# A change to a kernel

A Trainium2 kernel in raw Bass. Each change is traced through the code before it is run; then its result is given, and at the end why.

## The inputs

From the reference program:

~~~python
kernel_name = 'mk_adj_resnorm_d1_adj_r2_406f9f'
_drawn_inputs = setup_inputs
def setup_inputs(seed: int=0):
    np.random.seed(seed)
    _w = jnp.asarray
    def _rec_inputs():
        import jax
        import jax.numpy as jnp
        _gk = jax.random.key(seed)
        x = -0.0001538 + 1 * jax.random.normal(jax.random.fold_in(_gk, 1), (32, 256, 384), jnp.float32)
        _a = jax.random.bernoulli(jax.random.fold_in(_gk, 2), 0.0078125, (32, 256, 256))
        _af = _a.astype(jnp.float32)
        _af = _af * jax.random.uniform(jax.random.fold_in(_gk, 3), (32, 256, 256), jnp.float32, 0.05, 0.999992)
        adj = _af
        return (x, adj)
    x, adj = _rec_inputs()
    def _L0_gnn_setup():
        import jax, jax.numpy as jnp
        import numpy as np
        B, N, D, H = (8, 512, 384, 12)
        HD = D // H
        def _split_heads(x):
            b, n, _ = x.shape
            return x.reshape(b, n, H, HD).transpose(0, 2, 1, 3)
        key = jax.random.key(seed)
        ks = jax.random.split(key, 10)
        input_graph = jax.random.normal(ks[0], (B, N, D), dtype=jnp.float32)
        u = jax.random.uniform(ks[1], (B, N, N), dtype=jnp.float32)
        keep = jax.random.uniform(ks[2], (B, N, N)) < 0.15
        adj = jnp.where(keep, u, 0.0)
        s = 1.0 / np.sqrt(D)
        Wq = jax.random.normal(ks[3], (D, D), dtype=jnp.float32) * s
        bq = jnp.zeros((D,), dtype=jnp.float32)
        Wk = jax.random.normal(ks[4], (D, D), dtype=jnp.float32) * s
        bk = jnp.zeros((D,), dtype=jnp.float32)
        Wv = jax.random.normal(ks[5], (D, D), dtype=jnp.float32) * s
        bv = jnp.zeros((D,), dtype=jnp.float32)
        beta = jnp.asarray(0.1, dtype=jnp.float32)
        return {'input_graph': input_graph, 'adj': adj, 'Wq': Wq, 'bq': bq, 'Wk': Wk, 'bk': bk, 'Wv': Wv, 'bv': bv, 'beta': beta}
    _L0_gnn_all = _L0_gnn_setup()
    _L0_gnn_in = {k: v for k, v in _L0_gnn_all.items() if k in ('Wq', 'bq', 'Wk', 'bk', 'Wv', 'bv', 'beta')}
    del _L0_gnn_all
    return {'x': x, 'adj': adj, 'L0_gnn_Wq': _L0_gnn_in['Wq'], 'L0_gnn_bq': _L0_gnn_in['bq'], 'L0_gnn_Wk': _L0_gnn_in['Wk'], 'L0_gnn_bk': _L0_gnn_in['bk'], 'L0_gnn_Wv': _L0_gnn_in['Wv'], 'L0_gnn_bv': _L0_gnn_in['bv'], 'L0_gnn_beta': _L0_gnn_in['beta']}
def setup_inputs(seed=0):
    import zlib
    import numpy as np
    out = dict(_drawn_inputs(seed))
    spreads = {'L0_gnn_bq': (0.0, 0.322), 'L0_gnn_bk': (0.0, 0.8), 'L0_gnn_bv': (0.0, 0.1)}
    factors = {}
    for name, (base, spread) in spreads.items():
        noise = np.random.default_rng([zlib.crc32(name.encode()), seed]).standard_normal(out[name].shape)
        drawn = base * np.exp(spread * noise) if base else spread * noise
        out[name] = jnp.asarray(drawn.astype(out[name].dtype))
    for name, factor in factors.items():
        out[name] = (out[name] * factor).astype(out[name].dtype)
    return out
~~~

## The kernel

This version passes the check below. Lines that stand in the diff are not repeated here, as marked.

~~~python
from contextlib import ExitStack
import concourse.bass as bass
from concourse import mybir
F32 = mybir.dt.float32
F32R = mybir.dt.float32r
I32 = mybir.dt.int32
ALU = mybir.AluOpType
ACT = mybir.ActivationFunctionType
P = 128
MASKED = -9.0e15
BIG = 3.0e38
EPS = 1e-5
RSQRT_SEED = 0x5F3759DF
NEWTON = 3
DMA = 16
def graph_attention_program(nc, x, adj, wq, bq, wk, bk, wv, bv, beta, out):
    B, N, D = x.shape
    HD = 32
    H = D // HD
    T = N // P
    C = D // P
# ... lines 22 to 56 stand in the diff
        act_taken.append(act_taken[-1] + (kind in ACT_JOBS))
        dve_taken.append(dve_taken[-1] + (kind in DVE_JOBS))
    x_v = x.rearrange("b (t p) d -> b p t d", p=P)
    adj_v = adj.rearrange("b (t p) k -> b p t k", p=P)
    out_v = out.rearrange("b (t p) d -> b p t d", p=P)
    ctx = ExitStack()
    with ctx:
        def sb(name, shape, dt=F32):
# ... lines 65 to 93 stand in the diff
        stats = sb("stats", [P, T, 6])
        mean_var = sb("mean_var", [P, T, 2])
        var_eps = sb("var_eps", [P, T])
        half_bits = sb("half_bits", [P, T], I32)
        rstd = sb("rstd", [P, T])
        nt_a = sb("nt_a", [P, T])
# ... lines 100 to 106 stand in the diff
        last_var, last_rstd, last_a, last_b, last_c, last_shift = (
            sb(f"last_{name}", [P, T]) for name in ("var", "rstd", "a", "b", "c", "shift"))
        o_sb = sb("o_sb", [P, 2, T, D])
        def bank(name):
            return ctx.enter_context(nc.psum_tensor(name, [P, 512], F32))
        s_bank = [bank(f"s_bank{j}") for j in range(J)]
        t_bank = [bank(f"t_bank{n}") for n in range(NT)]
        j_bank = [bank(f"j_bank{n}") for n in range(NJ)]
# ... lines 115 to 121 stand in the diff
        ident_ready = sem("ident_ready")
        bias_scaled = sem("bias_scaled")
        w_high_ready = sem("w_high_ready")
        w_low_ready = sem("w_low_ready")
        job_ready = sem("job_ready")
        taken_a = sem("taken_a")
        taken_v = sem("taken_v")
        scores_ready = sem("scores_ready")
        max_ready = sem("max_ready")
        exp_ready = sem("exp_ready")
# ... lines 132 to 137 stand in the diff
        bias_ready = sem("bias_ready")
        res_ready = sem("res_ready")
        y_ready = sem("y_ready")
        stats_ready = sem("stats_ready")
        moments_ready = sem("moments_ready")
        var_ready = sem("var_ready")
        half_ready = sem("half_ready")
        chain = sem("chain")
        normed = sem("normed")
        last_chain = sem("last_chain")
        last_normed = sem("last_normed")
        passed_v, passed_p = sem("passed_v"), sem("passed_p")
        def wait(eng, s, value):
            if value > 0:
                eng.wait_ge(s, value)
        def wait_taken(eng, r):
            wait(eng, taken_a, act_taken[r + 1])
# ... lines 155 to 175 stand in the diff
            load_adj(0)
# ... lines 177 to 192 stand in the diff
            sp.wait_ge(out_done[0], DMA * (B // 2))
            sp.wait_ge(out_done[1], DMA * (B // 2 - 1 + T))
        @block.tensor
        def _(pe):
            def project(kind, a, n, b):
                if a == 0 and kind in "QKV" and n == 0:
                    pe.wait_ge(w_high_ready, 1 + "QKV".index(kind))
                wait(pe, taken_v, dve_taken[place["X", C - 1, n] + 1])
                q = "QKV".index(kind)
                m = 0
                for wp, xp in ((w_high, xt_high), (w_high, xt_low), (w_low, xt_high)):
                    if wp is w_low and n == 0:
                        pe.wait_ge(w_low_ready, 1 + q)
                    for c in range(C):
                        if kind == "V":
                            mm = pe.matmul(b[:, 0:D], xp[:, n % 2, c, a * P:(a + 1) * P], wp[:, q, c, :],
                                           start=(m == 0), stop=(m == 3 * C - 1))
                        else:
                            mm = pe.matmul(b[:, 0:N], wp[:, q, c, a * P:(a + 1) * P], xp[:, n % 2, c, :],
                                           start=(m == 0), stop=(m == 3 * C - 1))
                        m += 1
# ... lines 214 to 237 stand in the diff
                r = place[job]
                b = j_bank[r % NJ]
                if r >= NJ:
                    wait_taken(pe, r - NJ)
                if kind == "X":
                    mm = turn_x(a, n, b)
                elif kind == "O":
                    mm = values(a, n, b)
                elif kind == "G":
                    mm = turn_heads(a, n, b)
                else:
                    mm = project(kind, a, n, b)
                mm.then_inc(job_ready, 1)
            def scores(n, g):
                wait_taken(pe, place["K", g, n])
                wait(pe, max_ready, T * (H * n + J * g))
                for t in range(T):
                    for j in range(J):
                        rows = slice(HD * j, HD * (j + 1))
                        mm = pe.matmul(s_bank[j][:, t * N:(t + 1) * N], qk[rows, n % 2, 0, g, t * P:(t + 1) * P],
                                       qk[rows, n % 2, 1, g, :], start=True, stop=True)
# ... lines 259 to 268 stand in the diff
                                          probs[:, (T * s + t) % (T * NX), k * P:(k + 1) * P], ident[:, :])
                mm.then_inc(turned, 1)
            pe.wait_ge(ident_ready, 1)
            for job in first_jobs:
                run(job)
            scores(0, 0)
            for job in second_jobs:
# ... lines 276 to 282 stand in the diff
                        if h < H - J:
                            scores(n, h // J + 1)
                        elif n + 1 < B:
                            scores(n + 1, 0)
            for job in last_jobs:
                run(job)
        @block.scalar
# ... lines 290 to 296 stand in the diff
                                         ACT.Exp, bias=neg_max[:, n % 2, t, h:h + 1], scale=-1.0,
                                         accum_out=row_sum[:, n % 2, t, h:h + 1]).then_inc(exp_ready, 1)
            def take(job):
                kind, a, n = job
                if kind not in ACT_JOBS:
                    return
                b = j_bank[place[job] % NJ]
                wait_job(act, job)
# ... lines 305 to 321 stand in the diff
                nc.scalar.activation(w_high[:, n, :, :], w_raw[:, n, :, :], ACT.Identity,
                                     scale=scale if n == 0 else 1.0).then_inc(w_high_ready, 1)
            with nc.allow_non_contiguous_dma("a few small biases"):
                for n, b in enumerate((bq, bk)):
                    act.dma_start(qk_bias[:, n, :], b.rearrange("(g p) -> p g", p=P)).then_inc(qk_bias_in, DMA)
                act.dma_start(beta_col[:, :], beta.to_broadcast([P, 1])).then_inc(small_in, DMA)
                act.dma_start(bv_row[:, :], bv.rearrange("(a d) -> a d", a=1).to_broadcast([P, D])).then_inc(small_in, DMA)
            for job in first_jobs[:C]:
                take(job)
            weights_high(0)
            act.wait_ge(bias_scaled, 1)
            take(first_jobs[C])
            weights_high(1)
            for job in first_jobs[C + 1:]:
                take(job)
            weights_high(2)
            for h in range(2):
                exps(h)
            for job in second_jobs:
                take(job)
            for n in range(B):
                for h in range(H):
# ... lines 344 to 354 stand in the diff
                dve.sem_inc(passed_v, 1)
            def maxima(s):
                n, h = s // H, s % H
                dve.wait_ge(scores_ready, s + 1)
                if h == 0:
                    dve.wait_ge(bias_ready, n + 1)
                for t in range(T):
                    wait(dve, exp_ready, T * (s - NH) + t + 1)
                    take_wait()
                    nc.vector.tensor_tensor_reduce(
                        neg_scores[:, (T * s + t) % (T * NH), :], s_bank[h % J][:, t * N:(t + 1) * N],
                        bias_sb[:, n % 2, t, :], -1.0, BIG, ALU.add, ALU.min,
                        neg_max[:, n % 2, t, h:h + 1]).then_inc(max_ready, 1)
            def take(job):
                kind, a, n = job
                if kind not in DVE_JOBS:
                    return
                b = j_bank[place[job] % NJ]
                if kind == "K":
                    wait_job(dve, job)
                    ins = nc.vector.tensor_scalar(qk[:, n % 2, 1, a, :], b[:, 0:N], qk_bias[:, 1, a:a + 1], None, ALU.add)
                elif kind == "X":
                    dve.wait_ge(taken_a, act_taken[place[job] + 1])
                    ins = nc.vector.tensor_tensor(xt_low[:, n % 2, a, :], b[:, 0:N], xt_high[:, n % 2, a, :].bitcast(F32),
                                                  ALU.subtract)
# ... lines 380 to 406 stand in the diff
                    dve.wait_ge(y_ready, n + 1)
                nc.vector.bn_stats(stats[:, t, :], y_sb[:, t, :]).then_inc(stats_ready, 1)
            def gather_moments(n):
                wait(dve, normed, T * n)
                for t in range(T):
                    dve.wait_ge(stats_ready, T * n + t + 1)
                    take_wait()
                    nc.vector.bn_aggr(mean_var[:, t, :], stats[:, t, :]).then_inc(moments_ready, 1)
            def seed(n):
                dve.wait_ge(var_ready, n + 1)
                nc.vector.tensor_scalar(half_bits[:, :], var_eps[:, :].bitcast(I32), 1, None,
                                        ALU.logical_shift_right).then_inc(half_ready, 1)
            def norm_last():
                step = [0]
                def link(ins):
                    step[0] += 1
                    ins.then_inc(last_chain, 1)
                    dve.wait_ge(last_chain, step[0])
# ... lines 425 to 431 stand in the diff
                        ins.then_inc(last_chain, 1)
                        step[0] += 1
                link(ins)
                for t in range(T):
                    ins = nc.vector.bn_aggr(last_mean_var[:, t, :], last_stats[:, t, :])
                    if t < T - 1:
                        ins.then_inc(last_chain, 1)
                        step[0] += 1
                link(ins)
                link(nc.vector.tensor_scalar(last_var[:, :], last_mean_var[:, :, 1], 1.0, EPS, ALU.mult, ALU.add))
                link(nc.vector.tensor_scalar(last_half[:, :], last_var[:, :].bitcast(I32), 1, None,
                                             ALU.logical_shift_right))
                link(nc.vector.tensor_scalar(last_rstd[:, :].bitcast(I32), last_half[:, :], -1.0, float(RSQRT_SEED),
                                             ALU.mult, ALU.add))
                for _ in range(NEWTON):
                    link(nc.vector.tensor_tensor(last_a[:, :], last_rstd[:, :], last_rstd[:, :], ALU.mult))
                    link(nc.vector.tensor_tensor(last_b[:, :], last_a[:, :], last_var[:, :], ALU.mult))
                    link(nc.vector.tensor_scalar(last_c[:, :], last_b[:, :], -0.5, 1.5, ALU.mult, ALU.add))
                    link(nc.vector.tensor_tensor(last_rstd[:, :], last_rstd[:, :], last_c[:, :], ALU.mult))
                link(nc.vector.tensor_tensor(last_shift[:, :], last_mean_var[:, :, 0], last_rstd[:, :], ALU.mult))
                dve.wait_ge(out_done[1], DMA * (B // 2 - 1))
                take_wait()
                for t in range(T):
                    nc.vector.tensor_scalar(o_sb[:, 1, t, :], last_y[:, t, :], last_rstd[:, t:t + 1],
                                            last_shift[:, t:t + 1], ALU.mult, ALU.subtract).then_inc(last_normed, 1)
            def weights_low(n):
                dve.wait_ge(w_high_ready, n + 1)
                if n == 0:
                    ins = nc.vector.scalar_tensor_tensor(w_low[:, n, :, :], w_raw[:, n, :, :], scale,
                                                         w_high[:, n, :, :].bitcast(F32), ALU.mult, ALU.subtract)
                else:
                    ins = nc.vector.tensor_tensor(w_low[:, n, :, :], w_raw[:, n, :, :], w_high[:, n, :, :].bitcast(F32),
                                                  ALU.subtract)
                ins.then_inc(w_low_ready, 1)
            for job in first_jobs[:C]:
                take(job)
            dve.wait_ge(qk_bias_in, 2 * DMA)
            nc.vector.tensor_scalar(qk_bias[:, 0, :], qk_bias[:, 0, :], scale, None, ALU.mult).then_inc(bias_scaled, 1)
            weights_low(0)
            edges(0)
            weights_low(1)
            for job in first_jobs[C:]:
                take(job)
            maxima(0)
# ... lines 476 to 484 stand in the diff
                for h in range(H):
# ... lines 486 to 492 stand in the diff
                            if ahead < B * H:
                                maxima(ahead)
                    if h == 0 and n + 1 < B:
                        edges(n + 1)
                    if h % J == 0:
                        if h > 0:
# ... lines 499 to 514 stand in the diff
            def take_wait():
                pool.sem_inc(passed_p, 1)
            nc.gpsimd.memset(ident[:, :], 0.0).then_inc(ident_zero, 1)
            pool.wait_ge(ident_zero, 1)
            nc.gpsimd.affine_select(out=ident[:, :], in_=ident[:, :], compare_op=ALU.not_equal, fill=1.0, base=0,
                                    pattern=[[-1, P]], channel_multiplier=1).then_inc(ident_ready, 1)
            pool.wait_ge(small_in, 2 * DMA)
            def bias(n):
                pool.wait_ge(adj_in[n % 2], (n // 2 + 1) * DMA)
                wait(pool, bias_ready, n)
                take_wait()
                nc.gpsimd.tensor_scalar(adj_beta[:, :, :], adj_sb[:, n % 2, :, :], 0.0, beta_col[:, 0:1],
# ... lines 527 to 545 stand in the diff
                    step[0] += 1
                    ins.then_inc(chain, 1)
                    pool.wait_ge(chain, CHAIN * n + step[0])
                    take_wait()
                pool.wait_ge(moments_ready, T * (n + 1))
                take_wait()
                nc.gpsimd.tensor_scalar(var_eps[:, :], mean_var[:, :, 1], 1.0, EPS, ALU.mult, ALU.add).then_inc(var_ready, 1)
                pool.wait_ge(var_ready, n + 1)
                pool.wait_ge(half_ready, n + 1)
                take_wait()
                link(nc.gpsimd.tensor_scalar(rstd[:, :].bitcast(I32), half_bits[:, :], -1.0, float(RSQRT_SEED),
                                             ALU.mult, ALU.add))
                for _ in range(NEWTON):
                    link(nc.gpsimd.tensor_tensor(nt_a[:, :], rstd[:, :], rstd[:, :], ALU.mult))
                    link(nc.gpsimd.tensor_tensor(nt_b[:, :], nt_a[:, :], var_eps[:, :], ALU.mult))
                    link(nc.gpsimd.tensor_scalar(nt_c[:, :], nt_b[:, :], -0.5, 1.5, ALU.mult, ALU.add))
                    link(nc.gpsimd.tensor_tensor(rstd[:, :], rstd[:, :], nt_c[:, :], ALU.mult))
                link(nc.gpsimd.tensor_tensor(shift[:, :], mean_var[:, :, 0], rstd[:, :], ALU.mult))
                assert step[0] == CHAIN
                wait(pool, out_done[n % 2], (n // 2) * DMA)
                take_wait()
                for t in range(T):
                    nc.gpsimd.tensor_scalar(o_sb[:, n % 2, t, :], y_sb[:, t, :], rstd[:, t:t + 1], shift[:, t:t + 1],
                                            ALU.mult, ALU.subtract).then_inc(normed, 1)
            bias(0)
            residual(0)
# ... lines 572 to 583 stand in the diff
    import concourse.bacc as _bacc
    from concourse import mybir as _mybir
    from concourse.bass_utils import run_bass_kernel_spmd as _run
    nc = _bacc.Bacc("TRN2", target_bir_lowering=False, num_devices=1)
    arrays, args = {}, []
    for name in _INS:
        a = _np.ascontiguousarray(inputs[name])
        if a.ndim == 0 or name.endswith("beta"):
            a = a.reshape(1, 1)
        arrays[f"in_{name}_dram"] = a
        args.append(nc.dram_tensor(f"in_{name}_dram", a.shape, _mybir.dt.from_np(a.dtype), kind="ExternalInput").ap())
    shape = inputs["x"].shape
    args.append(nc.dram_tensor("out_0_dram", shape, _mybir.dt.float32, kind="ExternalOutput").ap())
    graph_attention_program(nc, *args)
    r = _run(nc, [arrays], core_ids=[0])
    return r.results[0]["out_0_dram"]
~~~

## The check

Each version is built for the chip and then run in the instruction-level simulator with its race detector on. The run must end, and the outputs must be finite and agree with the reference within bounds. A version can fail by a data race, a semaphore race, a deadlock, NaN or inf, wrong values, a read of memory that it has not written, or a refusal by the build. The simulator fills memory that was never written with NaN and refuses most reads of bytes that still belong to an earlier tile.

## Change 1, to the kernel above

~~~diff
--- before.py
+++ after.py
@@ -22,35 +22,57 @@
     G = D // P
     J = P // HD
     NH = 4
-    NX = 8
+    NX = 6
+    XB = 5
+    HV = 8
     NT = 2
     NJ = 2
-    NP = 8
+    NP = 6
     CHAIN = 4 * NEWTON + 2
     scale = float(HD) ** -0.5
+    def by_blocks(n, h):
+        return n < B - 1 and h < HV
     def jobs_of(n, h):
-        jobs = {
-            0: (("O", 2, n - 1),),
-            1: (("Q", 0, n + 1),),
-            2: (("G", 2, n - 1), ("K", 0, n + 1)),
-            3: (("V", 0, n + 1),),
-            4: (("O", 0, n),),
-            5: (("X", 0, n + 2), ("Q", 1, n + 1)),
-            6: (("G", 0, n), ("K", 1, n + 1)),
-            7: (("X", 1, n + 2), ("Q", 2, n + 1)),
-            8: (("O", 1, n),),
-            9: (("X", 2, n + 2), ("K", 2, n + 1)),
-            10: (("G", 1, n),),
-            11: (("V", 1, n + 1),),
-        }.get(h, ())
-        return tuple(job for job in jobs if 0 <= job[2] < B)
+        if n < B - 1:
+            jobs = {
+                0: (("O", 1, n - 2),),
+                1: (("Q", 0, n + 1),),
+                2: (("G", 1, n - 2), ("K", 0, n + 1)),
+                3: (("V", 0, n + 1),),
+                4: (("O", 2, n - 1),),
+                5: (("X", 0, n + 2), ("Q", 1, n + 1)),
+                6: (("G", 2, n - 1), ("K", 1, n + 1)),
+                7: (("X", 1, n + 2), ("Q", 2, n + 1)),
+                8: (("O", 0, n - 1),),
+                9: (("X", 2, n + 2), ("K", 2, n + 1)),
+                10: (("G", 0, n - 1),),
+                11: (("V", 1, n + 1),),
+            }
+        else:
+            jobs = {
+                0: (("O", 1, n - 2),),
+                1: (("O", 2, n - 1),),
+                2: (("G", 1, n - 2),),
+                3: (("G", 2, n - 1),),
+                5: (("O", 0, n),),
+                7: (("G", 0, n),),
+                8: (("O", 0, n - 1),),
+                9: (("O", 1, n - 1),),
+                10: (("G", 0, n - 1), ("G", 1, n - 1)),
+                11: (("O", 1, n),),
+            }
+        return tuple(job for job in jobs.get(h, ()) if 0 <= job[2] < B)
     first_jobs = tuple(("X", c, 0) for c in range(C))
     first_jobs += tuple(("Q", g, 0) for g in range(G)) + (("K", 0, 0),)
     second_jobs = tuple(("K", g, 0) for g in range(1, G))
     second_jobs += tuple(("V", t, 0) for t in range(T)) + tuple(("X", c, 1) for c in range(C))
-    last_jobs = (("O", G - 1, B - 1), ("G", G - 1, B - 1))
+    last_jobs = (("G", 1, B - 1), ("O", 2, B - 1), ("G", 2, B - 1))
     ring = [*first_jobs, *second_jobs, *(job for n in range(B) for h in range(H) for job in jobs_of(n, h)), *last_jobs]
     place = {job: r for r, job in enumerate(ring)}
+    turned_before = [0]
+    for step in range(B * H):
+        turned_before.append(turned_before[-1] + (not by_blocks(step // H, step % H)))
+    heads_slot = {job[1:]: i % 2 for i, job in enumerate([job for job in ring if job[0] == "O"])}
     ACT_JOBS, DVE_JOBS = "QVXO", "KXG"
     act_taken, dve_taken = [0], [0]
     for kind, _, _ in ring:
@@ -65,29 +87,30 @@
             return ctx.enter_context(nc.sbuf_tensor(name, shape, dt))
         def sem(name):
             return ctx.enter_context(nc.semaphore(name))
-        w_raw = sb("w_raw", [P, 3, C, D])
+        blocks = sb("blocks", [P, 2, 2 * J, HV, T, HD])
+        w_raw = blocks[:, 1, :, :, :, :].rearrange("p k h t q -> p (k h t q)")[:, 0:3 * C * D].rearrange(
+            "p (n c d) -> p n c d", n=3, c=C)
         w_high = sb("w_high", [P, 3, C, D], F32R)
         w_low = sb("w_low", [P, 3, C, D], F32R)
         qk_bias = sb("qk_bias", [P, 2, G])
         bv_row = sb("bv_row", [P, D])
         beta_col = sb("beta_col", [P, 1])
         ident = sb("ident", [P, P])
-        x_sb = sb("x_sb", [P, 2, T, D])
+        x_sb = sb("x_sb", [P, XB, T, D])
         adj_sb = sb("adj_sb", [P, 2, T, N])
         adj_beta = sb("adj_beta", [P, T, N])
-        not_edge = sb("not_edge", [P, T, N])
         bias_sb = sb("bias_sb", [P, 2, T, N])
-        x_res = sb("x_res", [P, 2, T, D])
         xt_high = sb("xt_high", [P, 2, C, N], F32R)
         xt_low = sb("xt_low", [P, 2, C, N], F32R)
         qk = sb("qk", [P, 2, 2, G, N])
-        v_sb = sb("v_sb", [P, 2, T, D])
+        v_sb = sb("v_sb", [P, 3, T, D])
         neg_scores = sb("neg_scores", [P, T * NH, N])
         neg_max = sb("neg_max", [P, 2, T, H])
         probs = sb("probs", [P, T * NX, N])
         row_sum = sb("row_sum", [P, 2, T, H])
         inv_sum = sb("inv_sum", [P, 2, T, H])
         probs_t = sb("probs_t", [P, NP, T, N])
+        shuffled = sb("shuffled", [P, 2, T, J, HV, T, HD])
         heads_t = sb("heads_t", [P, 2, N])
         att = sb("att", [P, 2, T, D])
         y_sb = sb("y_sb", [P, T, D])
@@ -100,7 +123,6 @@
         nt_b = sb("nt_b", [P, T])
         nt_c = sb("nt_c", [P, T])
         shift = sb("shift", [P, T])
-        last_y = sb("last_y", [P, T, D])
         last_stats = sb("last_stats", [P, T, 6])
         last_mean_var = sb("last_mean_var", [P, T, 2])
         last_half = sb("last_half", [P, T], I32)
@@ -115,7 +137,7 @@
         w_in = [sem(f"w_in{n}") for n in range(3)]
         qk_bias_in = sem("qk_bias_in")
         small_in = sem("small_in")
-        x_in = [sem(f"x_in{n}") for n in range(2)]
+        x_in = [sem(f"x_in{n}") for n in range(XB)]
         adj_in = [sem(f"adj_in{n}") for n in range(2)]
         out_done = [sem(f"out_done{n}") for n in range(2)]
         ident_zero = sem("ident_zero")
@@ -132,6 +154,8 @@
         turned = sem("turned")
         probs_t_v = sem("probs_t_v")
         probs_t_a = sem("probs_t_a")
+        blocks_ready = sem("blocks_ready")
+        shuffled_in = [sem(f"shuffled_in{n}") for n in range(2)]
         inv_ready = sem("inv_ready")
         not_edge_ready = sem("not_edge_ready")
         adj_beta_ready = sem("adj_beta_ready")
@@ -155,21 +179,44 @@
             wait(eng, taken_v, dve_taken[r + 1])
         def wait_job(eng, job):
             eng.wait_ge(job_ready, place[job] + 1)
-        def by_scalar(h):
-            return h % 3 == 1
-        act_copied = [sum(by_scalar(h % H) for h in range(s)) for s in range(B * H + 1)]
-        def wait_copied(eng, s):
-            wait(eng, probs_t_a, act_copied[s])
-            wait(eng, probs_t_v, s - act_copied[s])
+        def by_scalar(i):
+            return i < J * (B - 1) or i % 2 == 1
+        act_copied = [sum(by_scalar(i) for i in range(m)) for m in range(turned_before[-1] + 1)]
+        def wait_copied(eng, m):
+            wait(eng, probs_t_a, act_copied[m])
+            wait(eng, probs_t_v, m - act_copied[m])
+        def reader(i):
+            n, h = (i // J, HV + i % J) if i < J * (B - 1) else (B - 1, i - J * (B - 1))
+            return "O", h // J, n
+        def wait_probs_free(eng, s):
+            if s >= NX:
+                before = s - NX
+                if by_blocks(before // H, before % H):
+                    wait(eng, blocks_ready, before + 1 - turned_before[before])
+                else:
+                    wait(eng, turned, turned_before[before + 1])
         block = ctx.enter_context(nc.Block())
         @block.sync
         def _(sp):
             def load_w(n):
                 sp.dma_start(w_raw[:, n, :, :], (wq, wk, wv)[n].rearrange("(c p) n -> p c n", p=P)).then_inc(w_in[n], DMA)
             def load_x(n):
-                sp.dma_start(x_sb[:, n % 2, :, :], x_v[n]).then_inc(x_in[n % 2], DMA)
+                wait(sp, y_ready, n - XB + 1)
+                sp.dma_start(x_sb[:, n % XB, :, :], x_v[n]).then_inc(x_in[n % XB], DMA)
             def load_adj(n):
+                wait(sp, bias_ready, n - 1)
                 sp.dma_start(adj_sb[:, n % 2, :, :], adj_v[n]).then_inc(adj_in[n % 2], DMA)
+            def shuffle(n):
+                sp.wait_ge(blocks_ready, HV * (n + 1))
+                if n >= 2:
+                    wait_job(sp, ("O", 1, n - 2))
+                for c in range(J):
+                    for a in range(J):
+                        src = blocks[HD * a:HD * (a + 1), n % 2, c:2 * J:J, :, :, :]
+                        sp.dma_start(shuffled[HD * c:HD * (c + 1), n % 2, :, a, :, :, :], src).then_inc(shuffled_in[n % 2], DMA)
+            def store(n):
+                sp.wait_ge(normed, T * (n + 1))
+                sp.dma_start(out_v[n], o_sb[:, n % 2, :, :]).then_inc(out_done[n % 2], DMA)
             load_x(0)
             load_w(0)
             load_w(1)
@@ -177,16 +224,19 @@
             load_w(2)
             load_x(1)
             load_adj(1)
-            for n in range(B):
-                if n + 2 < B:
-                    wait_job(sp, ("X", C - 1, n))
-                    sp.wait_ge(res_ready, n + 1)
-                    load_x(n + 2)
-                    sp.wait_ge(bias_ready, n + 1)
-                    load_adj(n + 2)
-                if n >= 1:
-                    sp.wait_ge(normed, T * n)
-                    sp.dma_start(out_v[n - 1], o_sb[:, (n - 1) % 2, :, :]).then_inc(out_done[(n - 1) % 2], DMA)
+            load_x(2)
+            load_x(3)
+            load_adj(2)
+            for n in range(B - 1):
+                shuffle(n)
+                if n + 4 < B:
+                    load_x(n + 4)
+                if n + 3 < B:
+                    load_adj(n + 3)
+                if n >= 2:
+                    store(n - 2)
+            store(B - 3)
+            store(B - 2)
             for t in range(T):
                 sp.wait_ge(last_normed, t + 1)
                 sp.dma_start(out_v[B - 1, :, t, :], o_sb[:, 1, t, :]).then_inc(out_done[1], DMA)
@@ -214,24 +264,30 @@
                 return mm
             def turn_x(c, n, b):
                 if c == 0:
-                    pe.wait_ge(x_in[n % 2], (n // 2 + 1) * DMA)
-                for t in range(T):
-                    mm = pe.transpose(b[:, t * P:(t + 1) * P], x_sb[:, n % 2, t, c * P:(c + 1) * P], ident[:, :])
+                    pe.wait_ge(x_in[n % XB], (n // XB + 1) * DMA)
+                for t in range(T):
+                    mm = pe.transpose(b[:, t * P:(t + 1) * P], x_sb[:, n % XB, t, c * P:(c + 1) * P], ident[:, :])
                 return mm
             def values(g, n, b):
-                wait_copied(pe, H * n + J * (g + 1))
-                if g == 0:
-                    wait(pe, taken_a, act_taken[place["V", T - 1, n] + 1])
+                if by_blocks(n, J * g):
+                    pe.wait_ge(shuffled_in[n % 2], (n // 2 + 1) * J * J * DMA)
+                else:
+                    wait_copied(pe, turned_before[H * n + J * (g + 1)])
+                wait(pe, taken_a, act_taken[place["V", T - 1, n] + 1])
                 for k in range(T):
                     for j in range(J):
                         h = J * g + j
-                        mm = pe.matmul(b[HD * j:HD * (j + 1), 0:N], v_sb[:, n % 2, k, h * HD:(h + 1) * HD],
-                                       probs_t[:, (H * n + h) % NP, k, :], start=(k == 0), stop=(k == T - 1))
+                        if by_blocks(n, h):
+                            probs_k = shuffled[:, n % 2, k, :, h, :, :]
+                        else:
+                            probs_k = probs_t[:, turned_before[H * n + h] % NP, k, :]
+                        mm = pe.matmul(b[HD * j:HD * (j + 1), 0:N], v_sb[:, n % 3, k, h * HD:(h + 1) * HD],
+                                       probs_k, start=(k == 0), stop=(k == T - 1))
                 return mm
             def turn_heads(g, n, b):
                 wait(pe, taken_a, act_taken[place["O", g, n] + 1])
                 for t in range(T):
-                    mm = pe.transpose(b[:, t * P:(t + 1) * P], heads_t[:, (G * n + g) % 2, t * P:(t + 1) * P], ident[:, :])
+                    mm = pe.transpose(b[:, t * P:(t + 1) * P], heads_t[:, heads_slot[g, n], t * P:(t + 1) * P], ident[:, :])
                 return mm
             def run(job):
                 kind, a, n = job
@@ -259,10 +315,11 @@
                         if t == T - 1:
                             mm.then_inc(scores_ready, 1)
             def turn(s):
+                i = turned_before[s]
                 pe.wait_ge(exp_ready, T * (s + 1))
-                if s >= NT:
-                    wait_copied(pe, s - NT + 1)
-                b = t_bank[s % NT]
+                if i >= NT:
+                    wait_copied(pe, i - NT + 1)
+                b = t_bank[i % NT]
                 for t in range(T):
                     for k in range(T):
                         mm = pe.transpose(b[:, k * N + t * P:k * N + (t + 1) * P],
@@ -276,7 +333,8 @@
                 run(job)
             for n in range(B):
                 for h in range(H):
-                    turn(H * n + h)
+                    if not by_blocks(n, h):
+                        turn(H * n + h)
                     for job in jobs_of(n, h):
                         run(job)
                     if h % J == 0:
@@ -290,7 +348,7 @@
         def _(act):
             def exps(s):
                 n, h = s // H, s % H
-                wait(act, turned, s - NX + 1)
+                wait_probs_free(act, s)
                 for t in range(T):
                     act.wait_ge(max_ready, T * s + t + 1)
                     nc.scalar.activation(probs[:, (T * s + t) % (T * NX), :], neg_scores[:, (T * s + t) % (T * NH), :],
@@ -305,17 +363,22 @@
                 if kind == "Q":
                     ins = nc.scalar.activation(qk[:, n % 2, 0, a, :], b[:, 0:N], ACT.Identity, bias=qk_bias[:, 0, a:a + 1])
                 elif kind == "V":
-                    ins = nc.scalar.activation(v_sb[:, n % 2, a, :], b[:, 0:D], ACT.Identity)
+                    ins = nc.scalar.activation(v_sb[:, n % 3, a, :], b[:, 0:D], ACT.Identity)
                 elif kind == "X":
                     ins = nc.scalar.activation(xt_high[:, n % 2, a, :], b[:, 0:N], ACT.Identity)
                 else:
-                    ins = nc.scalar.activation(heads_t[:, (G * n + a) % 2, :], b[:, 0:N], ACT.Identity)
+                    heads, values = heads_t[:, heads_slot[a, n], :], b[:, 0:N]
+                    if by_blocks(n, J * a):
+                        heads = heads.rearrange("p (t a q) -> p a t q", t=T, a=J)
+                        values = values.rearrange("p (a t q) -> p a t q", t=T, a=J)
+                    ins = nc.scalar.activation(heads, values, ACT.Identity)
                 ins.then_inc(taken_a, 1)
             def copy_turned(s):
-                act.wait_ge(turned, s + 1)
-                if s >= NP:
-                    wait_job(act, ("O", (s - NP) % H // J, (s - NP) // H))
-                nc.scalar.activation(probs_t[:, s % NP, :, :], t_bank[s % NT][:, :].rearrange("p (k q) -> p k q", k=T),
+                i = turned_before[s]
+                act.wait_ge(turned, i + 1)
+                if i >= NP:
+                    wait_job(act, reader(i - NP))
+                nc.scalar.activation(probs_t[:, i % NP, :, :], t_bank[i % NT][:, :].rearrange("p (k q) -> p k q", k=T),
                                      ACT.Identity).then_inc(probs_t_a, 1)
             def weights_high(n):
                 act.wait_ge(w_in[n], DMA)
@@ -344,11 +407,12 @@
                     s = H * n + h
                     if s + 2 < B * H:
                         exps(s + 2)
-                    if by_scalar(h):
+                    if not by_blocks(n, h) and by_scalar(turned_before[s]):
                         copy_turned(s)
                     for job in jobs_of(n, h):
                         take(job)
-            take(last_jobs[0])
+            for job in last_jobs:
+                take(job)
         @block.vector
         def _(dve):
             def take_wait():
@@ -380,27 +444,33 @@
                 else:
                     wait_job(dve, job)
                     dve.wait_ge(inv_ready, G * n + a + 1)
-                    if a == 0:
-                        wait(dve, y_ready, n - 1)
+                    wait(dve, y_ready, n - 1)
                     ins = nc.vector.tensor_tensor(
                         att[:, n % 2, :, a * P:(a + 1) * P].rearrange("p t (j d) -> p t j d", j=J),
                         b[:, 0:N].rearrange("p (t j d) -> p t j d", t=T, j=J),
                         inv_sum[:, n % 2, :, J * a:J * (a + 1)].unsqueeze(3).to_broadcast([P, T, J, HD]), ALU.mult)
                 ins.then_inc(taken_v, 1)
             def copy_turned(s):
-                dve.wait_ge(turned, s + 1)
-                if s >= NP:
-                    wait_job(dve, ("O", (s - NP) % H // J, (s - NP) // H))
-                nc.vector.tensor_copy(probs_t[:, s % NP, :, :], t_bank[s % NT][:, :].rearrange(
+                i = turned_before[s]
+                dve.wait_ge(turned, i + 1)
+                if i >= NP:
+                    wait_job(dve, reader(i - NP))
+                nc.vector.tensor_copy(probs_t[:, i % NP, :, :], t_bank[i % NT][:, :].rearrange(
                     "p (k q) -> p k q", k=T)).then_inc(probs_t_v, 1)
+            def turn_blocks(n, h):
+                dve.wait_ge(exp_ready, T * (H * n + h + 1))
+                if h == 0 and n >= 2:
+                    dve.wait_ge(shuffled_in[n % 2], n // 2 * J * J * DMA)
+                slot = T * (H * n + h) % (T * NX)
+                nc.vector.transpose(blocks[:, n % 2, :, h, :, :].rearrange("p k t q -> p t k q"),
+                                    probs[:, slot:slot + T, :].rearrange("p t (k q) -> p t k q", q=HD)).then_inc(blocks_ready, 1)
             def invert(n, g):
                 dve.wait_ge(exp_ready, T * (H * n + J * (g + 1)))
                 nc.vector.reciprocal(inv_sum[:, n % 2, :, J * g:J * (g + 1)],
                                      row_sum[:, n % 2, :, J * g:J * (g + 1)]).then_inc(inv_ready, 1)
             def edges(n):
                 dve.wait_ge(adj_in[n % 2], (n // 2 + 1) * DMA)
-                wait(dve, bias_ready, n)
-                nc.vector.tensor_scalar(not_edge[:, :, :], adj_sb[:, n % 2, :, :], 0.0, MASKED,
+                nc.vector.tensor_scalar(bias_sb[:, n % 2, :, :], adj_sb[:, n % 2, :, :], 0.0, MASKED,
                                         ALU.is_le, ALU.mult).then_inc(not_edge_ready, 1)
             def moments(n, t):
                 if t == 0:
@@ -425,7 +495,8 @@
                     take_wait()
                 dve.wait_ge(taken_v, dve_taken[-1])
                 dve.wait_ge(res_ready, B)
-                link(nc.vector.tensor_tensor(last_y[:, :, :], att[:, 1, :, :], x_res[:, 1, :, :], ALU.add))
+                last_y = att[:, (B - 1) % 2, :, :]
+                link(nc.vector.tensor_tensor(last_y, last_y, x_sb[:, (B - 1) % XB, :, :], ALU.add))
                 for t in range(T):
                     ins = nc.vector.bn_stats(last_stats[:, t, :], last_y[:, t, :])
                     if t < T - 1:
@@ -476,9 +547,9 @@
             take(second_jobs[0])
             maxima(1)
             take(second_jobs[1])
+            weights_low(2)
             for s in range(2, J):
                 maxima(s)
-            weights_low(2)
             for job in second_jobs[2:]:
                 take(job)
             for n in range(B):
@@ -486,7 +557,9 @@
                     s = H * n + h
                     if h % J in (1, 2) and s + 3 < B * H:
                         maxima(s + 3)
-                    if not by_scalar(h):
+                    if by_blocks(n, h):
+                        turn_blocks(n, h)
+                    elif not by_scalar(turned_before[s]):
                         copy_turned(s)
                     if h % J == 3:
                         for ahead in (s + 3, s + 4):
@@ -499,16 +572,22 @@
                             invert(n, h // J - 1)
                         elif n >= 1:
                             invert(n - 1, G - 1)
-                    if h == 8 and n >= 1:
+                    if h == 8 and n >= 2:
                         for t in range(T):
-                            moments(n - 1, t)
-                        gather_moments(n - 1)
-                    if h == 9 and n >= 1:
-                        seed(n - 1)
+                            moments(n - 2, t)
+                        gather_moments(n - 2)
+                    if h == 9 and n >= 2:
+                        seed(n - 2)
                     for job in jobs_of(n, h):
                         take(job)
             invert(B - 1, G - 1)
-            take(last_jobs[1])
+            take(last_jobs[0])
+            for t in range(T):
+                moments(B - 2, t)
+            gather_moments(B - 2)
+            seed(B - 2)
+            for job in last_jobs[1:]:
+                take(job)
             norm_last()
         @block.gpsimd
         def _(pool):
@@ -527,19 +606,18 @@
                                         ALU.max, ALU.mult).then_inc(adj_beta_ready, 1)
                 pool.wait_ge(adj_beta_ready, n + 1)
                 pool.wait_ge(not_edge_ready, n + 1)
-                wait(pool, max_ready, T * H * (n - 1))
-                nc.gpsimd.tensor_tensor(bias_sb[:, n % 2, :, :], adj_beta[:, :, :], not_edge[:, :, :],
+                nc.gpsimd.tensor_tensor(bias_sb[:, n % 2, :, :], adj_beta[:, :, :], bias_sb[:, n % 2, :, :],
                                         ALU.add).then_inc(bias_ready, 1)
             def residual(n):
-                pool.wait_ge(x_in[n % 2], (n // 2 + 1) * DMA)
-                wait(pool, y_ready, n - 1)
-                nc.gpsimd.tensor_tensor(x_res[:, n % 2, :, :], x_sb[:, n % 2, :, :],
+                pool.wait_ge(x_in[n % XB], (n // XB + 1) * DMA)
+                pool.wait_ge(job_ready, place["X", C - 1, n] + 1)
+                nc.gpsimd.tensor_tensor(x_sb[:, n % XB, :, :], x_sb[:, n % XB, :, :],
                                         bv_row[:, :].unsqueeze(1).to_broadcast([P, T, D]), ALU.add).then_inc(res_ready, 1)
             def add_residual(n):
-                pool.wait_ge(taken_v, dve_taken[place["G", G - 1, n] + 1])
+                pool.wait_ge(taken_v, max(dve_taken[place["G", g, n] + 1] for g in range(G)))
                 pool.wait_ge(res_ready, n + 1)
                 wait(pool, normed, T * n)
-                nc.gpsimd.tensor_tensor(y_sb[:, :, :], att[:, n % 2, :, :], x_res[:, n % 2, :, :], ALU.add).then_inc(y_ready, 1)
+                nc.gpsimd.tensor_tensor(y_sb[:, :, :], att[:, n % 2, :, :], x_sb[:, n % XB, :, :], ALU.add).then_inc(y_ready, 1)
             def layer_norm(n):
                 step = [0]
                 def link(ins):
@@ -572,12 +650,14 @@
             for n in range(B):
                 if n + 1 < B:
                     bias(n + 1)
-                if n >= 1:
-                    add_residual(n - 1)
+                if n >= 2:
+                    add_residual(n - 2)
                 if n + 1 < B:
                     residual(n + 1)
-                if n >= 1:
-                    layer_norm(n - 1)
+                if n >= 2:
+                    layer_norm(n - 2)
+            add_residual(B - 2)
+            layer_norm(B - 2)
 _INS = ["x", "adj", "L0_gnn_Wq", "L0_gnn_bq", "L0_gnn_Wk", "L0_gnn_bk", "L0_gnn_Wv", "L0_gnn_bv", "L0_gnn_beta"]
 def kernel(**inputs):
     import numpy as _np
~~~

### Trace

1. The hunks in order.
   - Constants: NX 6, XB 5, HV 8, NP 6. `by_blocks`, `turned_before` and `heads_slot` are added; `jobs_of` and `last_jobs` reorder the ring.
   - Buffers: `blocks` is added with `w_raw` as a view of its half 1, and `shuffled` is added. `x_sb` has 5 slots, `v_sb` 3. `not_edge`, `x_res` and `last_y` go.
   - Semaphores: 5 of `x_in`, plus `blocks_ready` and `shuffled_in[2]`.
   - Helpers: `by_scalar`, `wait_copied`, `reader`, `wait_probs_free`.
   - SP: shuffle DMAs, moved loads and stores.
   - PE: `values` reads `shuffled` or `probs_t`; `turn` is indexed by i and skipped for block heads.
   - ACT: probs wait, `v_sb` slot, permuted heads, `copy_turned`.
   - DVE: `turn_blocks`, `copy_turned`, `edges` into `bias_sb`, `weights_low(2)` earlier, layer norm two batches late, new tail.
   - Pool: in-place `bias` and `residual`, shifted `add_residual` and `layer_norm`.

2. Sizes: B=32, T=2, C=3, G=3, J=4, H=12. `blocks` and `shuffled` take 32768 B each per partition. With w_high and w_low 27648, x_sb 15360, qk, probs and probs_t 12288 each, xt pair 12288, v_sb 9216, neg_scores 8192, adj and bias tiles 10240, att, y_sb and o_sb 15360 and the rest, the total is about 205.7 KB. The Trainium skill's SBUF page gives about 208 KiB (212992 B) usable, so it fits. `w_raw` needs 3456 floats of the 4096 in `blocks[:, 1]`.

3. Does `turn_blocks(1, 0)` overwrite `w_raw` early? `weights_low(n)` waits on `w_high_ready`, so ACT's reads precede it, and the DVE's own reads are covered by the `exp_ready` wait in `turn_blocks(1, 0)`, since ACT's exps wait for `max_ready` of maxima that the DVE issues after `weights_low(2)`. Closed.

4. Block arithmetic. The 32×32 transpose gives `blocks[32a+r, k, h, t, i]` = probability of query 128t+32a+i and key 32k+r. The DMA puts k = c+4kk at `shuffled[32c+r, kk, a, h, t, i]`, so the partition is key modulo 128. `shuffled[:, n % 2, k, :, h, :, :]` streams columns as (a t q), and ACT's `"p (a t q) -> p a t q"` into `"p (t a q) -> p a t q"` undoes the permutation. Values are right.

5. Shuffle counts. Sixteen DMAs add 256 per batch, and `values` waits `(n // 2 + 1) * J * J * DMA`. Batch n+2 starts only after `wait_job(sp, ("O", 1, n - 2))` for its own n, the last reader of that half. `turn_blocks(n, 0)` waits for shuffle n-2 before rewriting `blocks`. Full counts only are used.

6. `x_sb`: `load_x(5)` waits y_ready 1, so batch 0's `add_residual` has read slot 0. In-place `residual` waits for job X 2 of that batch, so PE has read it. `load_adj(n)` waits bias_ready n-1, covering batch n-2. `edges` writes `bias_sb` after the `exp_ready` wait of `turn_blocks`, and ACT's exps wait for `max_ready`, which covers the DVE's own maxima of the slot's former batch; Pool waits not_edge_ready. These close.

7. `v_sb`: V of n+1 overwrites batch n-2; its last reader, O 1 n-2, runs at step h=0 of n, before V at h=3. `inv_sum`: `invert(n, 1)` at h=8 follows G 1 n-2 at h=2. `wait_probs_free` for block step `before` asks `before + 1 - turned_before[before]`, the right count. The `heads_t` slots alternate by O order and each G comes before the second next O, including O 1 31 after G 0 30.

8. Does `copy_turned` ever wait for a job behind it? Middle batches: i=6 is (1, 10), reader(0) = O 2 0, run at step (1, 4). i=10 is (2, 10), reader(4) = O 2 1, run at (2, 4). Good. Last batch: i = 124 + h.
   - h=2, i=126: reader(120) = O 2 30, run at h=1. Good.
   - h=6, i=130: reader(124) = O 0 31, run at h=5. Good.
   - h=8 and 9: readers 126 and 127, also O 0 31. Good.
   - h=10, i=134: reader(128) gives h = 128-124 = 4, hence `("O", 1, 31)`. `jobs_of(31, 11)` holds it: one step later.

9. Who makes that copy? `by_scalar(134)`: 134 < 124 is false and 134 % 2 is 0, so the DVE. In the DVE loop at h=10, `copy_turned(s)` comes before `for job in jobs_of(n, h): take(job)`, and those jobs are G 0 30 and G 1 30, both in DVE_JOBS "KXG". So the DVE stops at `wait_job(dve, reader(i - NP))` with both G jobs untaken.

10. Can PE still reach O 1 31? At h=11 `turn` has i=135 and calls `wait_copied(pe, 134)`: copies 0 to 133, all before the stuck one. Its exp comes from `maxima` of head 11, issued on the DVE at h=7. So `turn` passes. `values` for O 1 31 would need `wait_copied(pe, 132)`, also satisfied.

11. But `run` first does `if r >= NJ: wait_taken(pe, r - NJ)` with NJ=2. The ring there reads O 0 30, O 1 30, G 0 30, G 1 30, O 1 31. So r-2 is G 0 30, and `wait(eng, taken_v, dve_taken[r + 1])` counts that job as taken by the DVE.
    - PE waits for the DVE to take G 0 30.
    - The DVE sits in `copy_turned` for i=134, ahead of that take, waiting for `job_ready` of O 1 31.
    - `taken_v` for G 0 30 is incremented only by `ins.then_inc(taken_v, 1)` in `take`, and `job_ready` for O 1 31 only by PE's `mm.then_inc(job_ready, 1)`.
    Neither line can be reached. The cycle closes on every schedule.

12. Could ACT break it? At h=11 its copy i=135 waits reader(129), also O 1 31, so ACT stops too; it never adds to `taken_v`. Pool's tail needs G 0 30 through `add_residual(30)`, so it stops as well.

13. Tail, briefly. Odd stores 1 to 29 give 15 completions, matching `DMA * (B // 2 - 1)`; `last_jobs` order matches the inverts. No earlier race was found in the printed lines. The DVE/PE cycle at step (31, 10) is certain and comes late in the run, so the forecast is that the kernel computes nearly all batches and then stops for ever.

Verdict before the run: it deadlocks (chance of passing: 4 in 100).

### Result

The version deadlocked.

~~~text
DeadlockException: Deadlock detected!
simulate(): machine quiescent with 9 timeline(s) still parked — deadlock:
  Core 0: DVE waits for PE, PE waits for DVE.
  Core 0: DVE is stuck at I-15450 (TensorCopy, kernel.py:458): job_ready (Sem119) is 540 and must be >= 541. PE I-7788 (Matmult, kernel.py:284) would add 1, but comes 9 instructions after I-7779, where PE is stuck; 3 more instructions would add to it.
  Core 0: PE is stuck at I-7779 (EventSemaphore, just before kernel.py:284): taken_v (Sem121) is 284 and must be >= 285. DVE I-15454 (TensorTensor, kernel.py:448) would add 1, but comes 2 instructions after I-15450, where DVE is stuck; 3 more instructions would add to it.
  Core 0: SP is stuck at I-793 (DMACopy, kernel.py:219): normed (Sem142) is 60 and must be >= 62. PL I-17604 (TensorScalarPtr, kernel.py:646) would add 1, but comes 34 instructions after I-17552, where PL is stuck; 1 more instruction would add to it.
  Core 0: PL is stuck at I-17552 (EventSemaphore, just before kernel.py:620): taken_v (Sem121) is 284 and must be >= 286. DVE I-15454 (TensorTensor, kernel.py:448) would add 1, but comes 2 instructions after I-15450, where DVE is stuck; 3 more instructions would add to it.
  Core 0: ACT is stuck at I-10822 (Activation, kernel.py:381): job_ready (Sem119) is 540 and must be >= 541. PE I-7788 (Matmult, 
~~~

## Trying a fix

Steps 8 to 11 found this: `job_ready` 540 lacks O 1 31 (ring place 540), and `taken_v` 284 lacks G 0 30. O 1 31 must leave PE before copy 134, without a third unread `heads_t` result; exchanging it with O 1 30, and their G jobs, supplies both.

~~~diff
--- before.py
+++ after.py
@@ -58,7 +58,7 @@
                 7: (("G", 0, n),),
                 8: (("O", 0, n - 1),),
-                9: (("O", 1, n - 1),),
-                10: (("G", 0, n - 1), ("G", 1, n - 1)),
-                11: (("O", 1, n),),
+                9: (("O", 1, n),),
+                10: (("G", 0, n - 1), ("G", 1, n)),
+                11: (("O", 1, n - 1),),
             }
         return tuple(job for job in jobs.get(h, ()) if 0 <= job[2] < B)
@@ -67,5 +67,5 @@
     second_jobs = tuple(("K", g, 0) for g in range(1, G))
     second_jobs += tuple(("V", t, 0) for t in range(T)) + tuple(("X", c, 1) for c in range(C))
-    last_jobs = (("G", 1, B - 1), ("O", 2, B - 1), ("G", 2, B - 1))
+    last_jobs = (("G", 1, B - 2), ("O", 2, B - 1), ("G", 2, B - 1))
     ring = [*first_jobs, *second_jobs, *(job for n in range(B) for h in range(H) for job in jobs_of(n, h)), *last_jobs]
     place = {job: r for r, job in enumerate(ring)}
~~~

At h=9, O 1 31 needs only copies 0 to 131 and the take of G 0 31 at h=7, so copies 134 and 135 can proceed. Every `heads_t` slot is still turned before reuse: G 0 31 precedes O 1 31, G 0 30 precedes O 1 30. The DVE tail takes G 1 30 before `moments(B - 2)`, and `invert(31, 1)` precedes G 1 31. Totals are unchanged. The remaining risk is a fault in the tail that the deadlock hid. Chance of passing: 88 in 100.

The patched version passed the check.

The run confirms that with O 1 31 at h=9 the program ends with right values; the patched version was not run on a chip. The patch cures the fault and keeps all buffers. It moves G 1 30 from h=10 into `last_jobs`, and `add_residual(B - 2)` waits for it there. The forecast's "needs only copies 0 to 131 and the take of G 0 31" is too narrow: `wait(pe, taken_a, act_taken[place["V", T - 1, n] + 1])` also applies. The DVE's copy 134 could instead follow its takes (not run).

## Why change 1 failed

A wait may name only a job that its producer can reach without a later instruction of the waiting engine. The rule comes from the code and the message: each engine stops in order at an unmet semaphore wait. Before the change, eight slots of `probs_t` made the copies of heads 8 to 11 wait for O 0 of their own batch, which ran at h = 4. The waits are in the program itself, so a chip would likely hang too (not run).

The trace in hindsight. The trace's forecast was right, and by the real cause. Steps 8 to 11 decided it, and they hold. Recounted: the ring has 544 places, with O 1 31 at 540, and G 0 30 is DVE take 285, all agreeing with the message. Step 12's forecast that ACT and Pool stop as well is also confirmed.

To carry over. When a ring of slots is shortened or the job order is changed, compute for every batch, the last one with its own order included, which job frees each reused slot. Then check that neither this job nor anything ahead of it in its engine's queue needs, directly or through other engines, an instruction that the waiting engine issues after its wait.
